# A change to a kernel

A Trainium2 kernel in raw Bass. Each change is traced through the code before it is run; then its result is given, and at the end why.

## The inputs

The reference program's inputs, by name, type and shape:

~~~text
x: float32 [3125, 48]
src: int32 [53125]
dst: int32 [53125]
edge_attr_40: float32 [53125, 40]
edge_weight: float32 [53125]
node_type_119: int32 [3125]
node_vec: float32 [3125]
L0_gnn_timestep: float32 [1]
L0_gnn_Wtm: float32 [128, 128]
L0_gnn_btm: float32 [128]
L0_gnn_W_in: float32 [48, 144]
L0_gnn_b_in: float32 [144]
L0_gnn_g_in: float32 [144]
L0_gnn_be_in: float32 [144]
L0_gnn_Wt1: float32 [128, 432]
L0_gnn_bt1: float32 [432]
L0_gnn_Wc1: float32 [144, 432]
L0_gnn_bc1: float32 [432]
L0_gnn_g1: float32 [432]
L0_gnn_be1: float32 [432]
L0_gnn_Wt2: float32 [128, 144]
L0_gnn_bt2: float32 [144]
L0_gnn_Wc2: float32 [432, 144]
L0_gnn_bc2: float32 [144]
L0_gnn_g2: float32 [144]
L0_gnn_be2: float32 [144]
L0_gnn_W_out: float32 [144, 48]
L0_gnn_b_out: float32 [48]
L0_gnn_g_out: float32 [48]
L0_gnn_be_out: float32 [48]
L1_gnn_W_self1: float32 [48, 48]
L1_gnn_W_neigh1: float32 [48, 48]
L1_gnn_b1: float32 [48]
L1_gnn_W_self2: float32 [48, 48]
L1_gnn_W_neigh2: float32 [48, 48]
L1_gnn_b2: float32 [48]
L3_gnn_W1: float32 [48, 40]
L3_gnn_b1: float32 [48]
L3_gnn_W2: float32 [48, 48]
L3_gnn_b2: float32 [48]
L3_gnn_emb: float32 [119, 32]
L3_gnn_adaptW: float32 [32, 32]
L3_gnn_gamma: float32 [48]
L3_gnn_beta: float32 [48]
~~~

## The kernel

This version passes the check below. Parts that the changes do not touch are left out, as marked.

~~~python
from contextlib import ExitStack
import numpy as np
import concourse.bass as bass
from concourse import mybir
F32 = mybir.dt.float32
F16 = mybir.dt.float16
I32 = mybir.dt.int32
ALU = mybir.AluOpType
ACT = mybir.ActivationFunctionType
AX = mybir.AxisListType.X
N, E, C, RBF, NEL, GD = 3125, 53125, 48, 40, 119, 32
P = 128
NT = -(-N // P)
NP = NT * P
TAIL = N - (NT - 1) * P
C3, C9 = 3 * C, 9 * C
C2P = 2 * C
EPS = 1e-5
LOW = 4096.0
WIN = 16
NWIN = -(-N // WIN)
NC = NWIN * WIN
CODE = 64
WCH = 4
NCHUNK = 4 * (-(-E // 512))
EP = NCHUNK * P
NB = NCHUNK // 4
QT = [6, 6, 6, 7]
QCOL = [0, 768, 1536, 2304]
QW = [768, 768, 768, NC - 2304]
QMAX = max(QW)
SW = 7 * P
M2, M3 = 4, 2
R2, R3 = C9 // M2, C3 // M3
# ... lines 35 to 42 stand in the diff
    return a, b, float(2 * np.pi - a - b)
def build(nc, d, out):
    with ExitStack() as ctx:
# ... lines 46 to 49 left out
        adj = sb("adj", [P, NT, NC], F16)
        big = sb("big", [P, 3600], F32)
        H = sb("H", [P, 7200], F16)
        S = sb("S", [P, 3, SW], F32)
        X = sb("X", [P, NT, C], F32)
        dinv_q = sb("dinv_q", [P, QMAX], F32)
        wreg = sb("wreg", [P, 1296], F32)
        bnst = sb("bnst", [P, M2, 8, 6], F32)
        mv = sb("mv", [P, M2, 2], F32)
        dinv = sb("dinv", [P, NT], F32)
        rdeg = sb("rdeg", [P, NT], F32)
        nvec = sb("nvec", [P, NT], F32)
        rtot = sb("rtot", [P, NT], F32)
        stat = sb("stat", [P, 2, NT], F32)
        sq = sb("sq", [P, C3], F32)
        comb = sb("comb", [P, C], F32)
        pidx = sb("pidx", [P, 1], F32)
        half = sb("half", [P, 1], F32)
        cols = sb("cols", [P, 31], F32)
# ... lines 69 to 72 left out
        ps = ctx.enter_context(nc.psum_tensor("ps", [P, 8, 512], F32))
        G_d = nc.dram_tensor("gate_edges", [NB, P, 4 * C], F32, kind="Internal").ap()
        E1_d = nc.dram_tensor("emb_src_edges", [NB, P, 4 * GD], F32, kind="Internal").ap()
        TN1_d = nc.dram_tensor("emb_nodes", [NP, GD], F32, kind="Internal").ap()
        HV_d = nc.dram_tensor("hv_nodes", [NP, HROW], F32, kind="Internal").ap()
# ... lines 78 to 83 stand in the diff
        hT = big[:, 1200:2400].rearrange("p (t f) -> p t f", f=C)
# ... lines 85 to 90 stand in the diff
        rst = big[:, 0:M2 * QMAX].rearrange("p (m w) -> p m w", w=QMAX)
        Sflat = S[:, :, :].rearrange("p a b -> p (a b)")
# ... lines 93 to 101 stand in the diff
        embT = wreg[0:GD, 704:704 + NEL]
        adaT = wreg[0:GD, 824:824 + GD]
# ... lines 104 to 133 left out
        cmp_w = Hf[0:104, 2320:2320 + NWIN * 4].rearrange("p (g w) -> p g w", g=4)
        attr = Sflat[0:RBF, 0:1024].rearrange("p (b e) -> p b e", b=2)
# ... lines 136 to 164 stand in the diff
                      ("bc2", M3), ("bt2", M3), ("g2", M3), ("be2", M3), ("tstep", 1)):
            CB[nm] = (at, w)
            at += w
        def col(nm, rows=P):
            a, w = CB[nm]
            return cols[0:rows, a:a + w]
        names = """in_small in_edges in_types in_x in_cw tables_tt tables_T t_onehot t_mm t_evac tn_stored
# ... lines 172 to 179 left out
            bn_mm bn_cent bn_sq bn_aff
# ... lines 181 to 188 stand in the diff
                self.eng, self.sem, self.n = eng, semaphore, 0
# ... lines 190 to 197 left out
        GROUPS = [1, 3, 3, 1, 1, 1, 1, 1]
        UNIT0 = [4 * sum(GROUPS[:i]) for i in range(9)]
        NODE_ORDER = {3: 0, 4: 1, 5: 2, 6: 3, 7: 4}
        FLIPS = [(x, list(range(y, min(y + 4, x + 1)))) for x in range(NT) for y in range(0, x + 1, 4)]
# ... lines 202 to 208 stand in the diff
                eng.wait_ge(s["n1_done"], sum(QT[:q + 1]))
# ... lines 210 to 213 left out
        def bc(ap, n):
            return ap.broadcast_to(n)
# ... lines 216 to 222 left out
        for nm, r in (("bc1", R2), ("bt1", R2), ("g1", R2), ("be1", R2),
                      ("bc2", R3), ("bt2", R3), ("g2", R3), ("be2", R3)):
            small.append((col(nm, r), d[nm]))
        @block.sync
        def _(sp):
# ... lines 228 to 237 left out
            sp.wait_ge(s["padz"], 1)
            def load_attr(b, par):
                sp.wait_ge(s["silu_done"], b + 1)
                sp.dma_start(attr[:, par, :], d["edge_attr"][:, bass.ds(b * 512, 512)]).then_inc(s[f"attr_in{par}"], 16)
            def store_gate(b, par):
                sp.wait_ge(s["g_evac"], b + 3)
                sp.dma_start(G_d[bass.ds(b, 1), :, :].rearrange("o p f -> (o p) f"), gst[:, par, :]).then_inc(s[f"gstored{par}"], 16)
            load_attr(0, 0)
# ... lines 246 to 252 stand in the diff
                sp.dma_start(o, i).then_inc(s["w0_in"], 16)
            with sp.Fori(0, NB // 2 - 1) as i:
# ... lines 255 to 318 left out
            sp.dma_start(lcw, d["edge_weight"]).then_inc(s["late_in"], 16)
            for q in range(4):
                sp.wait_ge(s["hv_ready"], q + 1)
                t0, t1 = 6 * q, 6 * q + QT[q]
                sp.dma_start(HV_d[P * t0:P * t1, 0:C].rearrange("(t p) f -> p t f", p=P), hT[:, t0:t1, :]).then_inc(s["hv_stored"], 16)
            sp.wait_ge(s["e1_st0"], 16 * NB)
            sp.wait_ge(s["e1_st1"], 16 * NB)
            def load_late(b, par):
# ... lines 327 to 341 stand in the diff
            step = Chain(pool, s["pool_step"])
            g.iota(pidx[:, :], [[0, 1]], base=0, channel_multiplier=1, allow_small_or_imprecise_dtypes=True).then_inc(s["consts"], 1)
            g.iota(iota16, [[1, P]], base=0, channel_multiplier=0, allow_small_or_imprecise_dtypes=True).then_inc(s["consts"], 1)
            g.iota(iota_w, [[CODE, NT], [1, WIN]], base=0, channel_multiplier=0, allow_small_or_imprecise_dtypes=True).then_inc(s["consts"], 1)
            g.memset(ones16, 1.0).then_inc(s["ones_ready"], 1)
            g.iota(wtab, [[WIN, NWIN]], base=0, channel_multiplier=0, allow_small_or_imprecise_dtypes=True).then_inc(s["consts"], 1)
            pool.wait_ge(s["consts"], 4)
# ... lines 349 to 360 left out
                pool.sem_inc(s["pool_passed"], 1)
                g.tensor_scalar(key[:, slot, 1, :, :], key[:, slot, 1, :, :], float(WIN), -1.0, ALU.min, ALU.max).then_inc(s["pool_step"], 1)
# ... lines 363 to 374 left out
                    pool.sem_inc(s["pool_passed"], 1)
# ... lines 376 to 382 left out
            def gather_batch(i, par, more=True):
                b = i * 2 + par
                pool.wait_ge(s[f"e1_in{par}"], i * 16 + 16)
                pool.sem_inc(s["pool_passed"], 1)
                first = isinstance(b, int) and b == 0
# ... lines 388 to 400 left out
                gather_batch(i, 1)
# ... lines 402 to 421 stand in the diff
            step = Chain(dve, s["dve_step"])
            dve.sem_inc(s["onehots_built"], 3)
            dve.sem_inc(s["g_evac"], 2)
            step(v.memset(w1t[:, C:P], 0.0))
            dve.wait_ge(s["consts"], 2)
# ... lines 427 to 476 left out
            def cutoff(wd, k, r, m, act_at):
# ... lines 478 to 486 left out
                step(v.tensor_scalar(r, r, 1.0, None, ALU.add))
# ... lines 488 to 499 stand in the diff
                v.tensor_copy(tn[:, 8 * j:8 * j + n, 0:2 * GD], ps[:, 4 + j, 0:64 * n].rearrange("p (t f) -> p t f", f=64)).then_inc(s["t_evac"], 1)
            def window_onehots(pair, slot, half_):
# ... lines 502 to 504 left out
                dve.wait_ge(s["win_done"], w + 1)
                for k in range(WCH):
                    v.tensor_scalar(mov[:, par, k, :], iota_w, key[:, slot, 0, half_, k:k + 1], None, ALU.is_equal)
                    last = v.tensor_scalar(sta[:, par, k, :], iota16, key[:, slot, 2, half_, k:k + 1], None, ALU.is_equal)
# ... lines 509 to 528 left out
            def sqrt_of(a, n, rows=P, meanwhile=()):
                nsq[0] += 1
                v.tensor_copy(sq[0:rows, 0:n], a).then_inc(s["var_ready"], 1)
# ... lines 532 to 538 stand in the diff
                out_h, tmp = out_h[:, t0:t1, :], tmp[:, t0:t1, :]
                mean, var = stat[:, 0, t0:t1], stat[:, 1, t0:t1]
                step(v.tensor_reduce(mean, src, AX, ALU.add))
                step(v.tensor_scalar(mean, mean, 1.0 / C, None, ALU.mult))
                step(v.tensor_tensor(out_h, src, bc(mean.unsqueeze(2), [P, n, C]), ALU.subtract))
                step(v.tensor_tensor(tmp, out_h, out_h, ALU.mult))
                step(v.tensor_reduce(var, tmp, AX, ALU.add))
                step(v.tensor_scalar(var, var, 1.0 / C, EPS, ALU.mult, ALU.add))
                sqrt_of(var, n, meanwhile=meanwhile)
                step(v.reciprocal(var, sq[:, 0:n]))
                scale = bc(var.unsqueeze(2), [P, n, C])
                if positive:
                    step(v.scalar_tensor_tensor(out_h, out_h, 0.0, scale, ALU.max, ALU.mult))
                else:
                    step(v.tensor_tensor(out_h, out_h, scale, ALU.mult))
# ... lines 554 to 592 left out
            def diagonal(op):
                for t in range(NT):
                    wd = min(P, NC - P * t)
                    i = v.tensor_tensor(adj[0:wd, t, P * t:P * t + wd], adj[0:wd, t, P * t:P * t + wd], ident16[0:wd, 0:wd], op)
                return i
# ... lines 598 to 606 left out
            def split(val, hview, scale=None, rest=None, relu=False, meanwhile=None):
                k = nsplit[0] = nsplit[0] + NPART
                k -= NPART
                rest = val if rest is None else rest
                def scaled(n):
                    if n == NPART:
                        return
                    a_, b_ = PARTS[n]
                    x_ = val[:, a_:b_, :]
                    if scale is None:
                        dve.sem_inc(s["h_scaled"], 1)
                    elif relu:
                        v.scalar_tensor_tensor(x_, x_, 0.0, bc(scale[:, a_:b_].unsqueeze(2), list(x_.shape)), ALU.max, ALU.mult).then_inc(s["h_scaled"], 1)
                    else:
                        v.tensor_tensor(x_, x_, bc(scale[:, a_:b_].unsqueeze(2), list(x_.shape)), ALU.mult).then_inc(s["h_scaled"], 1)
                scaled(0)
                for n, (a_, b_) in enumerate(PARTS):
                    scaled(n + 1)
                    if n == 0 and meanwhile is not None:
                        meanwhile()
                    if scale is not None:
                        dve.wait_ge(s["h_scaled"], k + n + 1)
                    dve.wait_ge(s["h_hi"], k + n + 1)
                    grouped = "p t (g f) -> p t g f"
                    v.tensor_tensor(rest[:, a_:b_, :].rearrange(grouped, f=C), val[:, a_:b_, :].rearrange(grouped, f=C), hview[:, a_:b_, :, 0, :],
                                    ALU.subtract).then_inc(s["h_res"], 1)
# ... lines 633 to 651 left out
            v.tensor_scalar(wreg[0:C2P, 0:C3], wreg[0:C2P, 0:C3], half[0:C2P, 0:1], None, ALU.mult).then_inc(s["w1_ready"], 1)
# ... lines 653 to 662 left out
            v.tensor_scalar(wreg[0:C2P, :], wreg[0:C2P, :], half[0:C2P, 0:1], None, ALU.mult).then_inc(s["w1_ready"], 1)
# ... lines 664 to 690 left out
            def fold(i, rows, m, F, gc, bc_, win):
# ... lines 692 to 713 left out
                dst = bigC3 if F == C3 else hA
# ... lines 715 to 724 left out
            ins.then_inc(s["w1_ready"], 1)
# ... lines 726 to 729 left out
# ... lines 730 to 741 stand in the diff
                step(v.tensor_tensor(hY[:, t0:t0 + n, :], hY[:, t0:t0 + n, :], bc(wreg[:, C3:C3 + C].unsqueeze(1), [P, n, C]), ALU.add))
            node_quarters(3, out_conv)
            dve.wait_ge(s["ident_in"], 16)
            diagonal(ALU.subtract).then_inc(s["adj_noi"], 1)
# ... lines 746 to 753 left out
            dve.sem_inc(s["w1_ready"], 1)
# ... lines 755 to 764 left out
            def sage(dst, relu):
                def fn(p_, t0, n):
                    a = hT[:, t0:t0 + n, :]
                    step(v.tensor_tensor(a, p_, bc(rdeg[:, t0:t0 + n].unsqueeze(2), [P, n, C]), ALU.mult))
                    step(v.tensor_tensor(a, a, hY[:, t0:t0 + n, :], ALU.add))
                    if relu:
                        step(v.tensor_scalar(dst[:, t0:t0 + n, :], a, 0.0, None, ALU.max))
                    else:
                        step(v.tensor_tensor(dst[:, t0:t0 + n, :], dst[:, t0:t0 + n, :], a, ALU.add))
# ... lines 774 to 781 left out
            def sage_end(p_, t0, n):
# ... lines 783 to 789 stand in the diff
                if not ys:
                    continue
                n, wx = len(ys), min(P, NC - P * x)
                src_ = ps[:, 4 + k % 4, 0:n * 64].bitcast(F16).rearrange("p (j c) -> p j c", j=n)[:, :, 0:wx]
# ... lines 794 to 864 stand in the diff
            act.sem_inc(s["silu_done"], 2)
            act.sem_inc(s["win_evac"], 2)
# ... lines 867 to 902 left out
            def sqrt_served(n, rows=P):
                nsq[0] += 1
                act.wait_ge(s["var_ready"], nsq[0])
                a.activation(sq[0:rows, 0:n], sq[0:rows, 0:n], ACT.Sqrt).then_inc(s["std_ready"], 1)
# ... lines 907 to 910 left out
            def split(val, hview, rest=None):
                k = nsplit[0]
                nsplit[0] += NPART
                rest = val if rest is None else rest
                def high(n):
                    if n == NPART:
                        return
                    a_, b_ = PARTS[n]
                    act.wait_ge(s["h_scaled"], k + n + 1)
                    a.activation(hview[:, a_:b_, :, 0, :], val[:, a_:b_, :].rearrange("p t (g f) -> p t g f", f=C), ACT.Copy).then_inc(s["h_hi"], 1)
                high(0)
                for n, (a_, b_) in enumerate(PARTS):
# ... lines 923 to 936 stand in the diff
            def bn_square(k, val, out_sq):
                for n, (a_, b_) in enumerate(PARTS):
                    act.wait_ge(s["bn_cent"], NPART * k + n + 1)
                    a.activation(out_sq[:, a_:b_, :], val[:, a_:b_, :], ACT.Square).then_inc(s["bn_sq"], 1)
                sqrt_served(val.shape[2])
            def relu_blocks(i, rows, m, bias):
                for q in range(4):
                    hw = QW[q] // 2
# ... lines 945 to 966 left out
            act.wait_ge(s["w1_ready"], 4)
# ... lines 968 to 971 left out
            evac_quarters(4)
            split(hA, H1, hT)
# ... lines 974 to 1012 stand in the diff
            for k in range(4):
                ins = mm(ps[0:1, 3, 0:NWIN], ones1[0:104, :], cmp_w[:, k, :], start=(k == 0), stop=(k == 3))
# ... lines 1015 to 1017 left out
            mm(ps[:, 0, 0:1], wtm, tw[:, 4:5], start=True, stop=True).then_inc(s["t_mm1"], 1)
# ... lines 1019 to 1198 left out
            feature_conv(1, R2, M2, wreg[:, :].rearrange("p (g f) -> p g f", g=3))
# ... lines 1200 to 1212 stand in the diff
                    spmm(i, q, 0, H1, (lambda: node_tiles(i, q - 1, wv)) if q else None)
                    if q == 0 and meanwhile is not None:
                        meanwhile()
                node_tiles(i, 3, wv)
# ... lines 1217 to 1243 left out
            for k, (x, ys) in enumerate(FLIPS):
# ... lines 1245 to 1251 left out
                for j, y in enumerate(ys):
                    if y != x:
                        nc.tensor.transpose(cols_[:, P * j:P * j + P], adj[:, x, P * y:P * y + P], id16)
                    ins = nc.tensor.transpose(rows_[0:wx, P * j:P * j + P], adj[:, y, P * x:P * x + wx], id16)
# ... lines 1256 to 1283 stand in the diff
    from concourse.bass_utils import run_bass_kernel_spmd as _run
    def arr(name):
        return np.asarray(x[name])
    def by_chunk(a, fill):
        full = np.full(EP, fill, a.dtype)
        full[:E] = a
        return np.ascontiguousarray(full.reshape(NCHUNK, P).T)
    def by_tile(a):
        full = np.zeros(NP, a.dtype)
# ... lines 1293 to 1304 left out
    ins = {
        "x": xp, "src": by_chunk(arr("src"), NP - 1), "dst": by_chunk(arr("dst"), NP - 1),
        "edge_attr": attr, "edge_weight": by_chunk(arr("edge_weight"), 0.0),
        "node_type": types, "node_vec": by_tile(arr("node_vec")),
        "freq": np.concatenate([freqs, freqs]), "timestep": arr(L0 + "timestep"),
        "Wtm": arr(L0 + "Wtm"), "btm": arr(L0 + "btm"), "W_in": arr(L0 + "W_in"), "b_in": arr(L0 + "b_in"),
# ... lines 1311 to 1319 left out
    for nm in ("bc1", "bt1", "g1", "be1"):
        ins[nm] = by_block(arr(L0 + nm), M2)
    for nm in ("bc2", "bt2", "g2", "be2"):
        ins[nm] = by_block(arr(L0 + nm), M3)
# ... lines 1324 to 1333 left out
~~~

## The check

Each version is built for the chip and then run in the instruction-level simulator with its race detector on. The run must end, and the outputs must be finite and agree with the reference within bounds. A version can fail by a data race, a semaphore race, a deadlock, NaN or inf, wrong values, a read of memory that it has not written, or a refusal by the build. The simulator fills memory that was never written with NaN and refuses most reads of bytes that still belong to an earlier tile.

## Change 1, to the kernel above

~~~diff
--- before.py
+++ after.py
@@ -35,8 +35,15 @@
 HALF = NC // 2
 SC = 7
 SCW = NC // SC
-HROW = C + GD + 2
+HROW = C + GD
 CA = C + 1
+SA = 4
+SB = NC // SA
+SH = SB // 2
+FG = 3
+FW = C // FG
+NTB = -(-SB // P)
+LB = 4
 def two_pi_parts():
     a = 6.28125
     b = float(np.float32(2 * np.pi - a))
@@ -78,6 +85,9 @@
         DI_d = nc.dram_tensor("dinv_row", [NP], F32, kind="Internal").ap()
         R2_d = nc.dram_tensor("relu2", [R2, M2, NC], F32, kind="Internal").ap()
         R3_d = nc.dram_tensor("relu3", [R3, M3, NC], F32, kind="Internal").ap()
+        XQ_d = nc.dram_tensor("x_nodes", [NP, C], F32, kind="Internal").ap()
+        HQ_d = nc.dram_tensor("h_nodes", [NP, C], F32, kind="Internal").ap()
+        TQ_d = nc.dram_tensor("tot_nodes", [NP], F32, kind="Internal").ap()
         ID_d = nc.dram_tensor("identity", [P, P], F16, kind="Internal").ap()
         bigC3 = big[:, :].rearrange("p (t f) -> p t f", f=C3)
         hA = big[:, 0:1200].rearrange("p (t f) -> p t f", f=C)
@@ -85,6 +95,8 @@
         hY = big[:, 2400:3600].rearrange("p (t f) -> p t f", f=C)
         H1 = H[:, 0:2400].rearrange("p (t g h f) -> p t g h f", g=1, h=2, f=C)
         H3 = H[:, :].rearrange("p (t g h f) -> p t g h f", g=3, h=2, f=C)
+        H98 = H[:, 0:NT * (C2P + 2)].rearrange("p (t m) -> p t m", m=C2P + 2)
+        H1n = H98[:, :, 0:C2P].rearrange("p t (g h f) -> p t g h f", g=1, f=C)
         Hf = H[:, :].bitcast(F32)
         HfC3 = Hf.rearrange("p (t f) -> p t f", f=C3)
         Hf1 = Hf[:, 0:1200].rearrange("p (t f) -> p t f", f=C)
@@ -93,9 +105,7 @@
         early = adj[:, :, :].rearrange("p a b -> p (a b)").bitcast(F32)
         typ = early[:, 0:NP].bitcast(I32)
         onehot_t = early[:, NP:2 * NP]
-        tn = early[:, 2 * NP:2 * NP + NT * 66].rearrange("p (t f) -> p t f", f=66)
-        nv_hi = early[:, 2 * NP + NT * 66:2 * NP + NT * 67].bitcast(F16)[:, 0:NT]
-        nv_lo = early[:, 2 * NP + NT * 67:2 * NP + NT * 68].bitcast(F16)[:, 0:NT]
+        tn = early[:, 2 * NP:2 * NP + NT * 64].rearrange("p (t f) -> p t f", f=64)
         wtm = wreg[:, 0:128]
         wt1 = wreg[:, 128:560]
         wt2 = wreg[:, 560:704]
@@ -136,29 +146,45 @@
         silu = Sflat[0:C + 1, 1024:2048].rearrange("p (b e) -> p b e", b=2)
         ones16 = dinv_q[:, 200:201].bitcast(F16)
         af = adj[:, :, :].rearrange("p a b -> p (a b)").bitcast(F32)
-        iota_n = adj[:, 0, :]
-        ohn = adj[:, 1:9, :].rearrange("p (b k) n -> p b k n", b=2)
-        o0 = 9 * NC // 2
-        ldst = Hf[:, 1200:1200 + NCHUNK].bitcast(I32)
-        lsrc_i = Hf[:, 1200 + NCHUNK:1200 + 2 * NCHUNK].bitcast(I32)
-        lsrc = Hf[:, 1200 + 2 * NCHUNK:1200 + 3 * NCHUNK]
-        lcw = Hf[:, 1200 + 3 * NCHUNK:1200 + 4 * NCHUNK]
-        cw_t = (Hf[:, 1200 + 4 * NCHUNK:1200 + 5 * NCHUNK], big[:, 2400:2400 + NCHUNK], big[:, 2400 + NCHUNK:2400 + 2 * NCHUNK])
-        o1 = o0
+        late0 = 1232
+        ldst = Hf[:, late0:late0 + NCHUNK].bitcast(I32)
+        lsrc_i = Hf[:, late0 + NCHUNK:late0 + 2 * NCHUNK].bitcast(I32)
+        lsrc = Hf[:, late0 + 2 * NCHUNK:late0 + 3 * NCHUNK]
+        lcw = Hf[:, late0 + 3 * NCHUNK:late0 + 4 * NCHUNK]
+        cw_t = (Hf[:, late0 + 4 * NCHUNK:late0 + 5 * NCHUNK], big[:, 2400:2400 + NCHUNK], big[:, 2400 + NCHUNK:2400 + 2 * NCHUNK])
+        lsa = dinv_q[:, 0:NCHUNK]
+        lsi = dinv_q[:, NCHUNK:2 * NCHUNK].bitcast(I32)
+        comb98 = wreg[0:C2P + 2, 416:416 + CA]
+        o1 = 0
         def late(words):
             nonlocal o1
             o1 += words
             return af[:, o1 - words:o1]
-        lg = late(8 * C).rearrange("p (b k f) -> p b k f", b=2, k=4)
-        le = late(8 * GD).rearrange("p (b k f) -> p b k f", b=2, k=4)
-        lh = late(8 * HROW).rearrange("p (b k f) -> p b k f", b=2, k=4)
-        ldot = late(8 * GD).rearrange("p (b k f) -> p b k f", b=2, k=4)
-        la = late(8).rearrange("p (b k) -> p b k", b=2)
-        lm = late(8 * C).rearrange("p (b k f) -> p b k f", b=2, k=4)
-        lmh = late(8 * CA).bitcast(F16).rearrange("p (b k h f) -> p b k h f", b=2, k=4, h=2)
-        lix = late(8).bitcast(I32).rearrange("p (b k) -> p b k", b=2)
-        aggS = late(NP)
-        combA = wreg[0:2 * CA, 0:CA]
+        iota_b = late(SB // 2).bitcast(F16)
+        amask = late(NCHUNK * SA // 2).bitcast(F16).rearrange("p (c a) -> p c a", a=SA)
+        ohn = late(LB * 4 * SB // 2).bitcast(F16).rearrange("p (b k n) -> p b k n", b=LB, k=4)
+        mst = late(LB * 4 * SA * C).bitcast(F16).rearrange("p (b k m a) -> p b k m a", b=LB, k=4, a=SA)
+        hl = late(LB * 4 * C).bitcast(F16).rearrange("p (b k m) -> p b k m", b=LB, k=4)
+        lg = late(LB * 4 * C).rearrange("p (b k f) -> p b k f", b=LB, k=4)
+        le = late(LB * 4 * GD).rearrange("p (b k f) -> p b k f", b=LB, k=4)
+        lh = late(LB * 4 * HROW).rearrange("p (b k f) -> p b k f", b=LB, k=4)
+        ldot = late(LB * 4 * GD).rearrange("p (b k f) -> p b k f", b=LB, k=4)
+        la = late(LB * 4).rearrange("p (b k) -> p b k", b=LB)
+        lm = late(LB * 4 * C).rearrange("p (b k f) -> p b k f", b=LB, k=4)
+        aggS = late(FG * SB).rearrange("p (g n) -> p g n", g=FG)
+        combG = late(FG * SA * C).rearrange("p (g a f) -> p g a f", g=FG, a=SA)
+        combT = late(FG * SA * C).rearrange("p (g a f) -> p g a f", g=FG, a=SA)
+        NQ = NTB * SA
+        xq = late(NQ * C).rearrange("p (t f) -> p t f", f=C)
+        hq = late(NQ * C).rearrange("p (t f) -> p t f", f=C)
+        eq = late(NQ * C).rearrange("p (t f) -> p t f", f=C)
+        wq = late(NQ * C).rearrange("p (t f) -> p t f", f=C)
+        totq = late(NQ)
+        statq = late(2 * NQ).rearrange("p (a t) -> p a t", a=2)
+        pa_col, pf_col, ph_col, tmp_col = (cols[:, k:k + 1] for k in range(4))
+        int_col = cols[:, 4:5].bitcast(I32)
+        int_src = cols[:, 5:6].bitcast(I32)
+        t98 = cols[0:C2P + 2, 6:7]
         CB = {}
         at = 0
         for nm, w in (("btm", 1), ("freq", 1), ("bc1", M2), ("bt1", M2), ("g1", M2), ("be1", M2),
@@ -181,8 +207,8 @@
             w0_in w1_in w1_ready w2_in w3_in w4_in w6_in fold_t fold_mm fold_w ring0 ring1 ring2 ring3
             cv_done cv_evac tr_done tr_evac self_done self_evac
             ident_ready ident_kept ident_in flip_done flip_evac flip_cols adj_i adj_noi adj_t e1_in0 e1_in1 e1_got0 e1_got1 e1_st0 e1_st1
-            hv_ready hv_stored late_in l_in0 l_in1 l_got0 l_got1 l_msg l_hi l_res l_lo l_oh l_mm
-            agg_evac agg_mm out_ready out_done padz""".split()
+            hv_ready hv_stored late_in l_in0 l_in1 l_in2 l_in3 l_got0 l_got1 l_got2 l_got3 l_msg l_hi l_lo l_oh l_sc l_mm
+            mask_ready late_step xq_kept xq_in agg_even agg_odd agg_mm out_ready out_done padz""".split()
         s = {n: sem(n) for n in names}
         class Chain:
             def __init__(self, eng, semaphore):
@@ -202,7 +228,7 @@
         FLIP_COLS = [sum(any(y != x for y in ys) for x, ys in FLIPS[:k + 1]) for k in range(len(FLIPS))]
         PARTS = [(t, min(t + 5, NT)) for t in range(0, NT, 5)]
         NPART = len(PARTS)
-        ENDS = [(0, 10, 7), (10, 20, 0), (20, NT, 1)]
+        ENDS = [(0, 2, 6, 1), (2, 4, 0, 2), (4, NTB, 1, 2)]
         FE0 = {1: 0, 2: 4 * 2 * M2}
         def quarter_used(eng, i, q):
             if i == 0:
@@ -246,7 +272,7 @@
             load_attr(1, 1)
             sp.wait_ge(s["t_evac"], 4)
             sp.dma_start(TN1_d.rearrange("(t p) f -> p t f", p=P), tn[:, :, 0:GD]).then_inc(s["tn_stored"], 16)
-            sp.dma_start(HV_d[:, C:HROW].rearrange("(t p) f -> p t f", p=P), tn[:, :, GD:2 * GD + 2]).then_inc(s["tn_stored"], 16)
+            sp.dma_start(HV_d[:, C:HROW].rearrange("(t p) f -> p t f", p=P), tn[:, :, GD:2 * GD]).then_inc(s["tn_stored"], 16)
             w = wreg
             for o, i in ((w[0:C, 0:C3], d["W_in"]), (w[C:C2P, 0:C3], d["W_in"]), (w[:, C3:2 * C3], pb("b_in")),
                          (w[:, 2 * C3:3 * C3], pb("g_in")), (w[:, 3 * C3:4 * C3], pb("be_in"))):
@@ -327,15 +353,32 @@
                 sp.wait_ge(s["l_msg"], b + 1)
                 sp.dma_start(lg[:, par, :, :].rearrange("p k f -> p (k f)"), G_d[bass.ds(b, 1), :, :].rearrange("o p f -> (o p) f")).then_inc(s[f"l_in{par}"], 16)
                 sp.dma_start(le[:, par, :, :].rearrange("p k f -> p (k f)"), E1_d[bass.ds(b, 1), :, :].rearrange("o p f -> (o p) f")).then_inc(s[f"l_in{par}"], 16)
-            with sp.Fori(0, NB // 2) as i:
-                load_late(i * 2, 0)
-                load_late(i * 2 + 1, 1)
-            for j, (t0, t1, _bank) in enumerate(ENDS):
+            for b in range(LB):
+                load_late(b, b)
+            sp.dma_start(XQ_d[0:NP, :].rearrange("(t p) f -> p t f", p=P), X[:, :, :]).then_inc(s["xq_kept"], 16)
+            sp.dma_start(HQ_d[0:NP, :].rearrange("(t p) f -> p t f", p=P), hA).then_inc(s["xq_kept"], 16)
+            sp.dma_start(TQ_d[0:NP].rearrange("(t p) -> p t", p=P), rtot[:, :], allow_slow_non_contiguous=True).then_inc(s["xq_kept"], 16)
+            with sp.Fori(1, NB // LB) as i:
+                for par in range(LB):
+                    load_late(i * LB + par, par)
+            sp.wait_ge(s["xq_kept"], 48)
+            for r0, t0, t1, n in ((0, 0, NTB - 1, P), (P * SA * (NTB - 1), NTB - 1, NTB, (NP - P * SA * (NTB - 1)) // SA)):
+                r1, q0, q1 = r0 + (t1 - t0) * n * SA, SA * t0, SA * t1
+                for o, i in ((xq, XQ_d), (hq, HQ_d)):
+                    sp.dma_start(o[0:n, q0:q1, :].rearrange("p (t a) f -> p t (a f)", a=SA), i[r0:r1, :].rearrange("(t p a) f -> p t (a f)", p=n, a=SA)).then_inc(s["xq_in"], 16)
+                sp.dma_start(totq[0:n, q0:q1].rearrange("p (t a) -> p t a", a=SA), TQ_d[r0:r1].rearrange("(t p a) -> p t a", p=n, a=SA)).then_inc(s["xq_in"], 16)
+            def rows_of(t, parts):
+                return out[P * SA * t:P * SA * t + SA * parts, :].rearrange("(p a) f -> p (a f)", a=SA)
+            for j, (t0, t1, _bank, _step) in enumerate(ENDS):
                 sp.wait_ge(s["out_ready"], j + 1)
-                full = min(t1, NT - 1)
-                sp.dma_start(out[P * t0:P * full, :].rearrange("(t p) f -> p t f", p=P), X[:, t0:full, :]).then_inc(s["out_done"], 16)
-            sp.dma_start(out[P * (NT - 1):N, :], X[0:TAIL, NT - 1, :]).then_inc(s["out_done"], 16)
-            sp.wait_ge(s["out_done"], 16 * (len(ENDS) + 1))
+                for t in range(t0, t1):
+                    n = min(P, (N - P * SA * t) // SA)
+                    sp.dma_start(rows_of(t, n), xq[0:n, SA * t:SA * t + SA, :].rearrange("p a f -> p (a f)")).then_inc(s["out_done"], 16)
+            whole = (N // SA) * SA
+            pw = (whole - P * SA * (NTB - 1)) // SA
+            sp.dma_start(out[whole:N, :].rearrange("(o a) f -> o (a f)", o=1),
+                         xq[pw:pw + 1, SA * (NTB - 1):SA * (NTB - 1) + N - whole, :].rearrange("p a f -> p (a f)")).then_inc(s["out_done"], 16)
+            sp.wait_ge(s["out_done"], 16 * (NTB + 1))
         @block.gpsimd
         def _(pool):
             g = nc.gpsimd
@@ -402,20 +445,21 @@
             gather_batch(NB // 2 - 1, 0, more=False)
             gather_batch(NB // 2 - 1, 1, more=False)
             pool.wait_ge(s["spmm_done"], UNIT0[8])
-            g.iota(iota_n, [[1, NC]], base=-(NC // 2), channel_multiplier=0, allow_small_or_imprecise_dtypes=True).then_inc(s["consts"], 1)
+            g.iota(iota_b, [[1, SB]], base=0, channel_multiplier=0, allow_small_or_imprecise_dtypes=True).then_inc(s["consts"], 1)
+            g.iota(combG, [[-FW, FG], [0, SA], [1, C]], base=0, channel_multiplier=0, allow_small_or_imprecise_dtypes=True)
+            g.iota(combT, [[0, FG], [1, SA], [0, C]], base=0, channel_multiplier=0, allow_small_or_imprecise_dtypes=True).then_inc(s["consts"], 1)
+            pool.wait_ge(s["late_step"], 1)
+            for a_ in range(SA):
+                ins = g.tensor_scalar(amask[:, :, a_], lsa, float(a_), None, ALU.is_equal)
+            ins.then_inc(s["mask_ready"], 1)
             pool.wait_ge(s["hv_stored"], 64)
             pool.wait_ge(s["late_in"], 48)
-            def gather_dst(b, par):
-                pool.wait_ge(s["l_hi"], b + 1)
-                g.tensor_copy(lix[:, par, :], ldst[:, bass.ds(b * 4, 4)]).then_inc(s["pool_step"], 1)
-                pool.wait_ge(s["pool_step"], b + (NWIN + 1))
-                pool.sem_inc(s["pool_passed"], 1)
+            for b in range(NB):
+                pool.wait_ge(s["l_msg"], b + 1)
                 for k in range(4):
-                    g.indirect_dma_start(out=lh[:, par, k, :], out_offset=None, in_=HV_d,
-                                         in_offset=bass.IndirectOffsetOnAxis(ap=lix[:, par, k:k + 1], axis=0)).then_inc(s[f"l_got{par}"], 16)
-            with pool.Fori(0, NB // 2) as i:
-                gather_dst(i * 2, 0)
-                gather_dst(i * 2 + 1, 1)
+                    c = b * 4 + k
+                    g.indirect_dma_start(out=lh[:, b % LB, k, :], out_offset=None, in_=HV_d,
+                                         in_offset=bass.IndirectOffsetOnAxis(ap=ldst[:, c:c + 1], axis=0)).then_inc(s[f"l_got{b % LB}"], 16)
         @block.vector
         def _(dve):
             v = nc.vector
@@ -488,12 +532,6 @@
                 step(v.tensor_tensor(wd, r, m, ALU.mult))
             cutoff(cw, Sflat[:, 0:NCHUNK], Sflat[:, NCHUNK:2 * NCHUNK], Sflat[:, 2 * NCHUNK:3 * NCHUNK], 2)
             v.memset(silu[:, :, :], 1.0).then_inc(s["padz"], 1)
-            step(v.tensor_copy(nv_hi, nvec[:, :]))
-            step(v.tensor_tensor(tn[:, :, 2 * GD + 1], nvec[:, :], nv_hi, ALU.subtract))
-            step(v.tensor_scalar(tn[:, :, 2 * GD + 1], tn[:, :, 2 * GD + 1], LOW, None, ALU.mult))
-            v.tensor_copy(nv_lo, tn[:, :, 2 * GD + 1])
-            step(v.tensor_copy(tn[:, :, 2 * GD], nv_hi))
-            step(v.tensor_copy(tn[:, :, 2 * GD + 1], nv_lo))
             for j in range(4):
                 n = min(8, NT - 8 * j)
                 dve.wait_ge(s["t_mm"], j + 1)
@@ -532,7 +570,7 @@
                 for b in meanwhile:
                     gate_out(b, b % 2, b // 2)
                 dve.wait_ge(s["std_ready"], nsq[0])
-            def layernorm(out_h, tmp, positive=True, src=None, meanwhile=(), tiles=(0, NT)):
+            def layernorm(out_h, tmp, positive=True, src=None, meanwhile=(), tiles=(0, NT), stat=stat):
                 t0, t1 = tiles
                 n = t1 - t0
                 src = (X[:, :, :] if src is None else src)[:, t0:t1, :]
@@ -730,12 +768,12 @@
             split(hA, H1, dinv)
             step(v.memset(wreg[:, 288:416], 1.0))
             v.memset(Sflat[:, :], 0.0).then_inc(s["w1_ready"], 1)
-            def node_quarters(i, fn):
+            def node_quarters(i, fn, width=C):
                 for q in range(4):
                     k = 4 * NODE_ORDER[i] + q
                     dve.wait_ge(s["nq_done"], k + 1)
                     n, t0 = QT[q], 6 * q
-                    fn(ps[:, 4 + q % 2, 0:n * C].rearrange("p (t f) -> p t f", f=C), t0, n)
+                    fn(ps[:, 4 + q % 2, 0:n * width].rearrange("p (t f) -> p t f", f=width), t0, n)
                     dve.sem_inc(s["nq_evac"], 1)
             def out_conv(p_, t0, n):
                 step(v.tensor_tensor(hY[:, t0:t0 + n, :], p_, bc(dinv[:, t0:t0 + n].unsqueeze(2), [P, n, C]), ALU.mult))
@@ -783,7 +821,14 @@
                 sage(X, False)(p_, t0, n)
                 layernorm(hA, hT, tiles=(t0, t0 + n))
             node_quarters(5, sage_end)
-            split(hA, H1, dinv)
+            step(v.tensor_copy(H98[:, :, C2P], nvec[:, :]))
+            step(v.tensor_tensor(stat[:, 0, :], nvec[:, :], H98[:, :, C2P], ALU.subtract))
+            v.tensor_scalar(H98[:, :, C2P + 1], stat[:, 0, :], LOW, None, ALU.mult)
+            split(hA, H1n, dinv, rest=hT)
+            step(v.tensor_scalar(t98, pidx[0:C2P + 2, :], float(C2P + 1), 1.0 / LOW, ALU.is_equal, ALU.mult))
+            step(v.tensor_scalar(comb98[:, C:CA], pidx[0:C2P + 2, :], float(C2P), None, ALU.is_equal))
+            step(v.tensor_tensor(comb98[:, C:CA], comb98[:, C:CA], t98, ALU.add))
+            v.tensor_copy(comb98[:, 0:C], comb[0:C2P + 2, :]).then_inc(s["w1_ready"], 1)
             for k, (x, ys) in enumerate(FLIPS):
                 dve.wait_ge(s["flip_done"], k + 1)
                 ys = [y for y in ys if y != x]
@@ -794,71 +839,104 @@
                 v.tensor_copy(adj[:, ys[0]:ys[0] + n, P * x:P * x + wx], src_).then_inc(s["flip_cols"], 1)
             dve.wait_ge(s["flip_cols"], FLIP_COLS[-1])
             dve.wait_ge(s["flip_evac"], len(FLIPS))
-            diagonal(ALU.add).then_inc(s["adj_t"], 1)
-            def light(dst, add):
-                def fn(p_, t0, n):
-                    a = hT[:, t0:t0 + n, :]
-                    step(v.tensor_tensor(a, p_, bc(dinv[:, t0:t0 + n].unsqueeze(2), [P, n, C]), ALU.mult))
-                    if add:
-                        step(v.tensor_tensor(dst[:, t0:t0 + n, :], dst[:, t0:t0 + n, :], a, ALU.add))
-                    else:
-                        step(v.tensor_copy(dst[:, t0:t0 + n, :], a))
-                return fn
-            node_quarters(6, light(hA, False))
-            split(hA, H1, dinv)
+            dve.sem_inc(s["adj_t"], 1)
+            def light_first(p_, t0, n):
+                a, scale = hT[:, t0:t0 + n, :], bc(dinv[:, t0:t0 + n].unsqueeze(2), [P, n, C])
+                v.tensor_copy(rtot[:, t0:t0 + n], p_[:, :, C])
+                step(v.tensor_tensor(a, p_[:, :, 0:C], hA[:, t0:t0 + n, :], ALU.add))
+                step(v.tensor_tensor(hA[:, t0:t0 + n, :], a, scale, ALU.mult))
+            def light_second(p_, t0, n):
+                a, scale = hT[:, t0:t0 + n, :], bc(dinv[:, t0:t0 + n].unsqueeze(2), [P, n, C])
+                step(v.tensor_tensor(a, p_, hA[:, t0:t0 + n, :], ALU.add))
+                step(v.tensor_tensor(a, a, scale, ALU.mult))
+                step(v.tensor_tensor(X[:, t0:t0 + n, :], X[:, t0:t0 + n, :], a, ALU.add))
+            node_quarters(6, light_first, CA)
+            split(hA, H1, dinv, rest=hT)
             dve.wait_ge(s["late_in"], 48)
+            step(v.tensor_scalar(lsi, lsrc_i, SA - 1, None, ALU.bitwise_and))
+            v.tensor_copy(lsa, lsi).then_inc(s["late_step"], 1)
             cutoff(lcw, *cw_t, 3)
-            step(v.tensor_copy(lsrc, lsrc_i))
-            step(v.tensor_scalar(lsrc, lsrc, float(-(NC // 2)), None, ALU.add))
-            step(v.scalar_tensor_tensor(combA, wreg[0:2 * CA, 288 + CA:288 + 2 * CA], 1.0 / LOW, wreg[0:2 * CA, 288:288 + CA], ALU.mult, ALU.add))
+            step(v.tensor_scalar(lsi, lsrc_i, 2, None, ALU.arith_shift_right))
+            step(v.tensor_copy(lsrc, lsi))
+            step(v.tensor_scalar(rdeg[:, :], nvec[:, :], LOW, None, ALU.mult))
+            step(v.tensor_copy(int_src, pidx[:, :]))
+            step(v.tensor_scalar(int_col, int_src, SA - 1, None, ALU.bitwise_and))
+            step(v.tensor_copy(pa_col, int_col))
+            step(v.tensor_scalar(int_col, int_src, 2, FW - 1, ALU.arith_shift_right, ALU.bitwise_and))
+            step(v.tensor_copy(pf_col, int_col))
+            step(v.tensor_scalar(int_col, int_src, 6, None, ALU.arith_shift_right))
+            step(v.tensor_copy(ph_col, int_col))
+            step(v.tensor_scalar(ph_col, ph_col, 1.0 / LOW - 1.0, 1.0, ALU.mult, ALU.add))
             def light_end(p_, t0, n):
-                light(X, True)(p_, t0, n)
+                light_second(p_, t0, n)
                 layernorm(hA, hT, tiles=(t0, t0 + n))
-                v.tensor_tensor(hT[:, t0:t0 + n, :], hA[:, t0:t0 + n, :], bc(nvec[:, t0:t0 + n].unsqueeze(2), [P, n, C]), ALU.mult).then_inc(s["hv_ready"], 1)
+                v.tensor_tensor(hT[:, t0:t0 + n, :], hA[:, t0:t0 + n, :], bc(rdeg[:, t0:t0 + n].unsqueeze(2), [P, n, C]), ALU.mult).then_inc(s["hv_ready"], 1)
             node_quarters(7, light_end)
-            dve.wait_ge(s["consts"], 5)
-            v.memset(aggS[0:2 * CA, NC:NP], 0.0)
-            dve.sem_inc(s["l_msg"], 2)
-            dve.sem_inc(s["l_res"], 2)
+            dve.wait_ge(s["consts"], 6)
+            dve.wait_ge(s["mask_ready"], 1)
+            dve.sem_inc(s["l_msg"], LB)
+            dve.sem_inc(s["l_sc"], LB)
             base = step.n
-            def message(b, par):
-                dve.wait_ge(s[f"l_in{par}"], (b - par) * 16 + 32)
-                dve.wait_ge(s[f"l_got{par}"], (b - par) * 32 + 64)
+            def one_hot(b, par, k):
+                return v.tensor_scalar(ohn[:, par, k, :], iota_b, lsrc[:, bass.ds(b * 4 + k, 1)], None, ALU.is_equal)
+            def spread(b, par):
+                dve.wait_ge(s["l_lo"], b + 1)
+                v.tensor_tensor(mst[:, par, :, :, :], bc(hl[:, par, :, :].unsqueeze(3), [P, 4, C2P, SA]),
+                                bc(amask[:, bass.ds(b * 4, 4), :].unsqueeze(2), [P, 4, C2P, SA]), ALU.mult).then_inc(s["l_sc"], 1)
+            def message(b, par, before=True):
+                dve.wait_ge(s[f"l_in{par}"], (b - par) * 8 + 32)
+                dve.wait_ge(s[f"l_got{par}"], (b - par) * 16 + 64)
                 n0 = b * 4 + base
                 v.tensor_tensor(ldot[:, par, :, :], le[:, par, :, :], lh[:, par, :, C:C + GD], ALU.mult).then_inc(s["dve_step"], 1)
                 dve.wait_ge(s["l_mm"], b + 1)
-                v.tensor_scalar(ohn[:, par, 0, :], iota_n, lsrc[:, bass.ds(b * 4, 1)], None, ALU.is_equal)
+                one_hot(b, par, 0)
                 dve.wait_ge(s["dve_step"], n0 + 1)
                 v.tensor_reduce(la[:, par, :], ldot[:, par, :, :], AX, ALU.add).then_inc(s["dve_step"], 1)
-                v.tensor_scalar(ohn[:, par, 1, :], iota_n, lsrc[:, bass.ds(b * 4 + 1, 1)], None, ALU.is_equal)
+                one_hot(b, par, 1)
                 dve.wait_ge(s["dve_step"], n0 + 2)
                 v.tensor_tensor(la[:, par, :], la[:, par, :], lcw[:, bass.ds(b * 4, 4)], ALU.mult).then_inc(s["dve_step"], 1)
+                one_hot(b, par, 2)
                 dve.wait_ge(s["dve_step"], n0 + 3)
                 v.tensor_tensor(lm[:, par, :, :], lg[:, par, :, :], bc(la[:, par, :].unsqueeze(2), [P, 4, C]), ALU.add).then_inc(s["dve_step"], 1)
+                one_hot(b, par, 3).then_inc(s["l_oh"], 1)
                 dve.wait_ge(s["dve_step"], n0 + 4)
                 v.tensor_tensor(lm[:, par, :, :], lm[:, par, :, :], lh[:, par, :, 0:C], ALU.mult).then_inc(s["l_msg"], 1)
-                v.tensor_scalar(ohn[:, par, 2, :], iota_n, lsrc[:, bass.ds(b * 4 + 2, 1)], None, ALU.is_equal)
-                dve.wait_ge(s["l_hi"], b + 3)
-                v.tensor_tensor(lm[:, par, :, :], lm[:, par, :, :], lmh[:, par, :, 0, 0:C], ALU.subtract).then_inc(s["l_res"], 1)
-                v.tensor_scalar(ohn[:, par, 3, :], iota_n, lsrc[:, bass.ds(b * 4 + 3, 1)], None, ALU.is_equal).then_inc(s["l_oh"], 1)
-            with dve.Fori(0, NB // 2) as i:
-                message(i * 2, 0)
-                message(i * 2 + 1, 1)
+                if before:
+                    spread(b - 1, (par - 1) % LB)
+                dve.wait_ge(s["l_hi"], b + 1)
+                parts = hl[:, par, :, :].rearrange("p k (g h f) -> p (k g) h f", h=2, f=FW)
+                v.scalar_tensor_tensor(parts[:, :, 1, :], parts[:, :, 0, :], -LOW, lm[:, par, :, :].rearrange("p k (g f) -> p (k g) f", f=FW),
+                                       ALU.mult, ALU.add).then_inc(s["l_lo"], 1)
+            for par in range(LB):
+                message(par, par, par > 0)
+            with dve.Fori(1, NB // LB) as i:
+                for par in range(LB):
+                    message(i * LB + par, par)
+            spread(NB - 1, LB - 1)
             step.n = base + 4 * NB
+            step(v.tensor_scalar(combG, combG, pf_col, ph_col, ALU.is_equal, ALU.mult))
+            step(v.tensor_scalar(combT, combT, pa_col, None, ALU.is_equal))
+            v.tensor_tensor(combG, combG, combT, ALU.mult).then_inc(s["late_step"], 1)
+            dve.wait_ge(s["xq_in"], 96)
+            step(v.tensor_scalar(totq, totq, 1e-8, None, ALU.max))
+            step(v.reciprocal(totq, totq))
             dve.wait_ge(s["w6_in"], 32)
-            for j, (t0, t1, bank) in enumerate(ENDS):
-                n = t1 - t0
+            dve.wait_ge(s["l_mm"], NB + LB)
+            for g_ in range(FG):
+                v.tensor_copy(aggS[:, g_, SH:SB], ps[:, 2 * g_ + 1, 0:SH]).then_inc(s["agg_odd"], 1)
+            for j, (t0, t1, bank, stride) in enumerate(ENDS):
+                n, q0, q1 = SA * (t1 - t0), SA * t0, SA * t1
                 dve.wait_ge(s["agg_mm"], j + 1)
-                agg = ps[:, bank, 0:n * CA].rearrange("p (t f) -> p t f", f=CA)
-                tot, x_, y_ = rtot[:, t0:t1], hT[:, t0:t1, :], hY[:, t0:t1, :]
-                step(v.tensor_scalar(tot, agg[:, :, C], 1e-8, None, ALU.max))
-                step(v.reciprocal(tot, tot))
-                step(v.tensor_tensor(x_, agg[:, :, 0:C], bc(tot.unsqueeze(2), [P, n, C]), ALU.mult))
-                step(v.tensor_tensor(x_, x_, hA[:, t0:t1, :], ALU.add))
-                layernorm(hY, hA, positive=False, src=hT, tiles=(t0, t1))
+                x_, y_ = eq[:, q0:q1, :], wq[:, q0:q1, :]
+                for t in range(t0, t1):
+                    ins = v.tensor_tensor(eq[:, SA * t:SA * t + SA, :], ps[:, bank + stride * (t - t0), 0:SA * C].rearrange("p (a f) -> p a f", f=C),
+                                          bc(totq[:, SA * t:SA * t + SA].unsqueeze(2), [P, SA, C]), ALU.mult)
+                step(ins)
+                step(v.tensor_tensor(x_, x_, hq[:, q0:q1, :], ALU.add))
+                layernorm(wq, hq, positive=False, src=eq, tiles=(q0, q1), stat=statq)
                 step(v.tensor_tensor(y_, y_, bc(wreg[:, 512:512 + C].unsqueeze(1), [P, n, C]), ALU.mult))
                 step(v.tensor_tensor(y_, y_, bc(wreg[:, 512 + C:512 + 2 * C].unsqueeze(1), [P, n, C]), ALU.add))
-                v.tensor_tensor(X[:, t0:t1, :], X[:, t0:t1, :], y_, ALU.add).then_inc(s["out_ready"], 1)
+                v.tensor_tensor(xq[:, q0:q1, :], xq[:, q0:q1, :], y_, ALU.add).then_inc(s["out_ready"], 1)
         @block.scalar
         def _(act):
             a = nc.scalar
@@ -923,14 +1001,14 @@
                     high(n + 1)
                     act.wait_ge(s["h_res"], k + n + 1)
                     a.activation(hview[:, a_:b_, :, 1, :], rest[:, a_:b_, :].rearrange("p t (g f) -> p t g f", f=C), ACT.Copy, scale=LOW).then_inc(s["h_ready"], 1)
-            def evac_quarters(i, serve=None):
+            def evac_quarters(i, serve=None, rows=C2P):
                 for q in range(4):
                     u = UNIT0[i] + q
                     act.wait_ge(s["spmm_done"], u + 1)
                     if q >= 2:
                         quarter_used(act, i, q - 2)
                     bank, hw = 2 * (u % 2), QW[q] // 2
-                    a.activation(S[0:C2P, q % 2, 0:QW[q]].rearrange("p (c w) -> p c w", c=2), ps[0:C2P, bank:bank + 2, 0:hw],
+                    a.activation(S[0:rows, q % 2, 0:QW[q]].rearrange("p (c w) -> p c w", c=2), ps[0:rows, bank:bank + 2, 0:hw],
                                  ACT.Copy).then_inc(s["spmm_evac"], 1)
                     if serve and q:
                         serve(QT[q - 1])
@@ -974,39 +1052,36 @@
             sqrt_served(NT)
             evac_quarters(5, sqrt_served)
             sqrt_served(QT[3])
-            split(hA, H1)
+            split(hA, H1n, hT)
             for k, (x, ys) in enumerate(FLIPS):
                 act.wait_ge(s["flip_done"], k + 1)
                 wx = min(P, NC - P * x)
                 w = min(P * len(ys), NC - P * ys[0])
                 a.activation(adj[0:wx, x, P * ys[0]:P * ys[0] + w], ps[0:wx, k % 4, 0:256].bitcast(F16)[:, 0:w],
                              ACT.Copy).then_inc(s["flip_evac"], 1)
-            evac_quarters(6)
-            split(hA, H1)
+            evac_quarters(6, rows=C2P + 2)
+            split(hA, H1, hT)
             act.wait_ge(s["cw_ready"], 2)
             a.activation(cw_t[1], cw_t[1], ACT.Sin).then_inc(s["t_emb"], 1)
             evac_quarters(7, sqrt_served)
             sqrt_served(QT[3])
-            act.sem_inc(s["l_hi"], 2)
-            def parts(b, par):
-                act.wait_ge(s["l_msg"], b + 3)
-                act.wait_ge(s["l_mm"], b + 1)
-                a.activation(lmh[:, par, :, :, C], lh[:, par, :, C + GD:HROW], ACT.Copy)
-                a.activation(lmh[:, par, :, 0, 0:C], lm[:, par, :, :], ACT.Copy).then_inc(s["l_hi"], 1)
-                act.wait_ge(s["l_res"], b + 3)
-                a.activation(lmh[:, par, :, 1, 0:C], lm[:, par, :, :], ACT.Copy, scale=LOW).then_inc(s["l_lo"], 1)
-            with act.Fori(0, NB // 2) as i:
-                parts(i * 2, 0)
-                parts(i * 2 + 1, 1)
-            act.wait_ge(s["l_mm"], NB + 2)
-            for c in range(SC):
-                a.activation(aggS[0:2 * CA, c * SCW:(c + 1) * SCW], ps[0:2 * CA, c, 0:SCW], ACT.Copy).then_inc(s["agg_evac"], 1)
-            for t0, t1, _bank in ENDS:
-                sqrt_served(t1 - t0)
+            def high_part(b, par):
+                act.wait_ge(s["l_msg"], b + LB + 1)
+                act.wait_ge(s["l_sc"], b + 1)
+                a.activation(hl[:, par, :, :].rearrange("p k (g h f) -> p (k g) h f", h=2, f=FW)[:, :, 0, :],
+                             lm[:, par, :, :].rearrange("p k (g f) -> p (k g) f", f=FW), ACT.Copy, scale=1.0 / LOW).then_inc(s["l_hi"], 1)
+            with act.Fori(0, NB // LB) as i:
+                for par in range(LB):
+                    high_part(i * LB + par, par)
+            act.wait_ge(s["l_mm"], NB + LB)
+            for g_ in range(FG):
+                a.activation(aggS[:, g_, 0:SH], ps[:, 2 * g_, 0:SH], ACT.Copy).then_inc(s["agg_even"], 1)
+            for t0, t1, _bank, _step in ENDS:
+                sqrt_served(SA * (t1 - t0))
         @block.tensor
         def _(pe):
             mm = nc.tensor.matmul
-            for nm, n in (("win_done", 2), ("gate_done", 2), ("l_mm", 2)):
+            for nm, n in (("win_done", 2), ("gate_done", 2), ("l_mm", LB)):
                 pe.sem_inc(s[nm], n)
             pe.wait_ge(s["c0_cmp"], 4)
             pe.wait_ge(s["ones_row"], 1)
@@ -1200,13 +1275,13 @@
             folded(1, R2, M2, C3)
             feature_conv(2, R3, M3, wreg[:, 720:1152].rearrange("p (g f) -> p g f", g=3))
             folded(2, R3, M3, C)
-            def node_tiles(i, q, wv):
+            def node_tiles(i, q, wv, rows=C2P, width=C):
                 k = 4 * NODE_ORDER[i] + q
                 pe.wait_ge(s["spmm_evac"], UNIT0[i] + q + 1)
                 if k >= 2:
                     pe.wait_ge(s["nq_evac"], k - 1)
                 for j in range(QT[q]):
-                    ins = mm(ps[:, 4 + q % 2, C * j:C * j + C], S[0:C2P, q % 2, P * j:P * j + P], wv, start=True, stop=True)
+                    ins = mm(ps[:, 4 + q % 2, width * j:width * j + width], S[0:rows, q % 2, P * j:P * j + P], wv, start=True, stop=True)
                 ins.then_inc(s["nq_done"], 1)
             def node_conv(i, wv, meanwhile=None):
                 for q in range(4):
@@ -1256,28 +1331,51 @@
                 ins.then_inc(s["flip_done"], 1)
             pe.wait_ge(s["flip_evac"], len(FLIPS))
             pe.wait_ge(s["adj_t"], 1)
-            node_conv(6, comb[0:C2P, :])
+            pe.wait_ge(s["w1_ready"], 6)
+            def spmm_with_tot(q, midway=None):
+                u = UNIT0[6] + q
+                pe.wait_ge(s["spmm_evac"], u - 1)
+                bank, hw = 2 * (u % 2), QW[q] // 2
+                for t in range(NT):
+                    if q == 0 and t % 5 == 0:
+                        pe.wait_ge(s["h_ready"], NPART * 6 + t // 5 + 1)
+                    if t == 10 and midway is not None:
+                        midway()
+                    for c in range(2):
+                        ins = mm(ps[0:C2P + 2, bank + c, 0:hw], H98[:, t, :], adj[:, t, QCOL[q] + c * hw:QCOL[q] + (c + 1) * hw],
+                                 start=(t == 0), stop=(t == NT - 1))
+                ins.then_inc(s["spmm_done"], 1)
+            for q in range(4):
+                spmm_with_tot(q, (lambda: node_tiles(6, q - 1, comb98, C2P + 2, CA)) if q else None)
+            node_tiles(6, 3, comb98, C2P + 2, CA)
             node_conv(7, comb[0:C2P, :])
-            def scatter(b, par, first, last):
+            def scatter(b, par, first=False, last=False):
                 pe.wait_ge(s["l_oh"], b + 1)
-                pe.wait_ge(s["l_lo"], b + 1)
+                pe.wait_ge(s["l_sc"], b + LB + 1)
                 for k in range(4):
-                    for c in range(SC):
-                        ins = mm(ps[0:2 * CA, c, 0:SCW], lmh[:, par, k, :, :].rearrange("p h f -> p (h f)"), ohn[:, par, k, c * SCW:(c + 1) * SCW],
-                                 start=(first and k == 0), stop=(last and k == 3))
+                    for g_ in range(FG):
+                        for c in range(2):
+                            ins = mm(ps[:, 2 * g_ + c, 0:SH], mst[:, par, k, 2 * FW * g_:2 * FW * (g_ + 1), :].rearrange("p m a -> p (m a)"), ohn[:, par, k, c * SH:(c + 1) * SH],
+                                     start=(first and k == 0), stop=(last and k == 3))
                 ins.then_inc(s["l_mm"], 1)
             pe.wait_ge(s["nq_evac"], 20)
-            scatter(0, 0, True, False)
-            scatter(1, 1, False, False)
-            with pe.Fori(1, NB // 2 - 1) as i:
-                scatter(i * 2, 0, False, False)
-                scatter(i * 2 + 1, 1, False, False)
-            scatter(NB - 2, 0, False, False)
-            scatter(NB - 1, 1, False, True)
-            for t0, t1, bank in ENDS:
+            for par in range(LB):
+                scatter(par, par, first=(par == 0))
+            with pe.Fori(1, NB // LB - 1) as i:
+                for par in range(LB):
+                    scatter(i * LB + par, par)
+            for par in range(LB):
+                scatter(NB - LB + par, par, last=(par == LB - 1))
+            pe.wait_ge(s["late_step"], 2)
+            for t0, t1, bank, stride in ENDS:
                 for t in range(t0, t1):
-                    pe.wait_ge(s["agg_evac"], -(-min(P * (t + 1), NC) // SCW))
-                    ins = mm(ps[:, bank, CA * (t - t0):CA * (t - t0) + CA], aggS[0:2 * CA, P * t:P * t + P], combA, start=True, stop=True)
+                    n = min(P, SB - P * t)
+                    for g_ in range(FG):
+                        pe.wait_ge(s["agg_even"], g_ + 1)
+                        if P * t + n > SH:
+                            pe.wait_ge(s["agg_odd"], g_ + 1)
+                        ins = mm(ps[0:n, bank + stride * (t - t0), 0:SA * C], aggS[:, g_, P * t:P * t + n],
+                                 combG[:, g_, :, :].rearrange("p a f -> p (a f)"), start=(g_ == 0), stop=(g_ == FG - 1))
                 ins.then_inc(s["agg_mm"], 1)
 def kernel(**x):
     import concourse.bacc as _bacc
~~~

### Trace

1. The diff in order.
 - Constants: HROW 82 to 80; SA=4, SB=784, SH=392, FG=3, FW=16, NTB=7, LB=4.
 - DRAM: XQ_d, HQ_d and TQ_d are new.
 - `H98`/`H1n` views of H; `tn` shrinks to 64 wide.
 - Late layout: `late0`=1232, `lsa`/`lsi` in dinv_q, `comb98` in wreg, `late` restarts at adj word 0, scalars in `cols`.
 - Semaphore names and ENDS change.
 - SP: load_late over 4 slots, node stores and reloads, output by rows of 4.
 - Pool: iotas, `amask`, unrolled gathers.
 - DVE: no re-added diagonal; light_first/second; message and spread; ends.
 - ACT: evac rows, high_part, agg_even.
 - PE: spmm_with_tot, scatter on banks 0-5, ends on banks 6,7 / 0,2 / 1,3,5.

2. Space. `adj` has 25*3136/2 = 39200 words. The late sum is 392+832+6272+3072+768+768+512+1280+512+16+768+2352+576+576+5376+28+56 = 24156, which fits. H98 takes 25*98 = 2450 halves = 1225 words, below late0=1232, so late DMAs into `ldst` cannot touch it. The last late word is 1232+5*416 = 3312 of 3600. lsa and lsi fill 832 = QMAX exactly.

3. Does dropping the diagonal change the values? The flips transpose an adjacency without I. The identity term is restored algebraically. ACT's split also takes hT as rest, so both sides agree.

4. The total. Columns 96 and 97 of H98 hold nvec high and LOW*residual. comb98 column 48 is 1 at row 96 and 1/LOW at row 97, which reconstructs it. Width 49 times 7 tiles is 343 of 512 columns. Rows 96-97 of S beyond column 832 come from `v.memset(Sflat[:, :], 0.0)`, on all partitions. comb98 columns 0:48 copy `comb[0:98]`; rows 96-97 must be zero. The lines that build `comb` (declared [P, C]) are left out, so this stays a residual risk.

5. Ordering of H98. The C2P+1 write carries no increment, but `w1_ready` is incremented by a later instruction of the same in-order Vector queue, and PE waits for 6. Visible increments are 651, 662, 724, the Sflat memset, `dve.sem_inc(s["w1_ready"], 1)` and the new one: six. Any further one would lie in left-out lines.

6. spmm_with_tot. For u=UNIT0[6]+q it waits spmm_evac at u-1, meaning unit u-2, the last unit on that bank pair, is evacuated. The lambda over q is called within its own trip.

7. Message pipeline, slots b%4. l_msg starts at 4. b=0: load waits 1, gather waits 1, both met. b=4: both wait 5, which message(0) supplies at its final read of lg and lh. l_in waits `(b - par) * 8 + 32`: 32, then 64; l_got: 64, then 128, the full counts of all DMAs on that slot. Since the next use of a slot is issued only after l_msg, two batches never share a count, which is the hazard the Trainium skill describes in DMA: Bandwidth & Descriptors.

8. Could hl be overwritten early? high_part(b) waits l_sc b+1; initial 4 plus spread(b-4) gives b+1. It waits l_msg b+5, supplied by message(b). The low half waits l_hi b+1, and spread waits l_lo b+1. lm is rewritten at b+4, after l_hi and l_lo of b were waited on DVE. mst and ohn: message(b) waits l_mm b+1, i.e. scatter(b-4); spread(b-1) runs after message(b-1) waited l_mm b. All closed.

9. Is there a cycle? scatter(b-4) needs l_sc b+1 from spread(b-4), issued in message(b-3), before message(b) waits. high_part(b) needs spread(b-4) as well. The last, b=103, is followed by `spread(NB - 1, LB - 1)`. dve_step has 4 increments per message, matching `n0 = b*4 + base`. l_mm ends at 108 = NB+LB. No cycle.

10. Scaling. rdeg = nvec*LOW makes lh, hence lm, LOW times true. hi = lm/LOW, low = lm - LOW*hi, weights 1 and 1/LOW. Row p = h*64+f*4+a within a group; pa = p&3, pf = (p>>2)&15, ph = p>>6; ph_col gives 1 or 1/LOW. combG's iota is f-16g, equal to pf only for the right column. Padded edges have src 3199>>2 = 799, outside 784, so no match.

11. Operand legality. spread uses three free dims per operand, [4,96,4]; the outputs of lm and hl merge to (k g). PSUM outputs are 392 fp32 per bank, one bank per matmul. Pool touches SBUF only.

12. Pool. `consts` goes 4, 5, 6; DVE waits 6. The iotas wait spmm_done 48, so adj is dead. amask waits late_step 1, set by DVE between stages 6 and 7; mask_ready precedes any spread. `ldst` follows late_in 48.

13. Node round trip. SP stores X, hA and rtot after load_late has passed l_msg, released after the last layernorm's step waits. xq_kept 48 = 3 DMAs. Reload: tiles 0-5 take rows 0-3071, the second takes n=32, rows 3072-3199; six DMAs, 96.

14. Tile 6: matmul n=16, while DVE reads all 128 partitions of bank 5. Are rows 16+ unwritten? Scatter wrote all 128 rows of bank 5, so they are finite. totq, hq and xq partitions 32+ keep old adjacency bytes, written earlier at tiles well below the partial last one; count patterns read as finite fp32. These rows never leave: output uses 13 rows plus row 13 for node 3124. out_done is 8 DMAs = 16*(NTB+1).

15. Bank conflicts at the end. ACT reads even banks, DVE odd ones, after l_mm 108. PE writes banks 0,2 after agg_even reached 3 and banks 1,3,5 after agg_odd 3 (already waited at tile 3). DVE then reads 6,7 while PE writes others. The Trainium skill's PSUM page makes same-bank access by two engines the danger, and none is left.

16. Layernorm ends: 8, 8, 12 square roots, `sqrt_served(SA * (t1 - t0))` matches. sq is 144 wide.

17. Weighing: every changed buffer has a visible closing wait. The riskiest access is comb rows 96-97, decided by left-out lines; next, wreg 416:465 and w1_ready's count. Among what is printed, the hl slot reuse looks riskiest and `act.wait_ge(s["l_sc"], b + 1)` closes it. The forecast is a pass.

Verdict before the run: it passes the check (chance of passing: 73 in 100).

### Result

The version passed the check. It also gave the right result on a Trainium2 chip.

## Why change 1 passed

A near version failed with a data race:

~~~text
RaceCondition: Single-core race (core 0)
READ(adj) without proper synchronization with prior op WRITE(adj) which is DVE instruction #3543, but this READ is only synchronized with DVE instructions through #3540.
Prior Instruction I-4331 : DVE TensorTensor wait:S[dve_step]>=657 out=[dt.float32@adj_set+17544:[[39200, 128], [1, 576]]] in=[dt.float32@adj_set+17544:[[39200, 128], [1, 576]], dt.float32@adj_set+18120:[[39200, 128], [1, 576]]] op=AluOpType.mult  update:S[dve_step]++1
[cut]
~~~

From that version to this one:

~~~diff
--- before.py
+++ after.py
@@ -917,5 +917,5 @@
             step(v.tensor_scalar(combG, combG, pf_col, ph_col, ALU.is_equal, ALU.mult))
             step(v.tensor_scalar(combT, combT, pa_col, None, ALU.is_equal))
-            step(v.tensor_tensor(combG, combG, combT, ALU.mult))
+            v.tensor_tensor(combG, combG, combT, ALU.mult).then_inc(s["late_step"], 1)
             dve.wait_ge(s["xq_in"], 96)
             step(v.tensor_scalar(totq, totq, 1e-8, None, ALU.max))
@@ -1367,4 +1367,5 @@
             for par in range(LB):
                 scatter(NB - LB + par, par, last=(par == LB - 1))
+            pe.wait_ge(s["late_step"], 2)
             for t0, t1, bank, stride in ENDS:
                 for t in range(t0, t1):
~~~

The easiest break is `combG`. DVE finishes it with `v.tensor_tensor(combG, combG, combT, ALU.mult).then_inc(s["late_step"], 1)`, and PE reads it as the moving operand of the end matmuls. `pe.wait_ge(s["late_step"], 2)` before the ENDS loop keeps it right: the first count comes from `v.tensor_copy(lsa, lsi)`, the second only from this multiply.

The near version used a plain `step`, which orders DVE alone, and had no PE wait. Its message names the writer: output at adj_set+17544, 576 words, which is `combG` by the sum of the `late` sizes, with `combT` at +18120. The reader is cut; likely it is the first end matmul. The other waits did not cover it. Scatter's `l_sc` wait reaches only `spread(NB - 1, LB - 1)`; the three DVE instructions that follow are the two compares and the multiply, which fits #3540 and #3543. Tiles 0 to 2 wait on `agg_even`, which ACT raises without waiting for the multiply. `agg_odd`, raised by DVE after it, is first waited at tile 3, since 512 exceeds SH = 392.

The rule: engines synchronise only through semaphores, so PE needs a wait reaching the producer. It comes from the Trainium skill's architecture page, and the message reports it broken. The chip run was right as well.

The trace in hindsight. The forecast was right. Steps 7 to 9 decided most of it: the slot counts of `l_msg`, `l_in`, `l_got`, `l_sc` and `l_mm` recount correctly, as do 24156 words, 48 units, 96 and 108. Step 5's line numbers are each one too low: the printed increments stand at 652, 663 and 725, and the lines it names are left out; its count of six stands. The gap is `combG`: step 10 checks its values and step 15 the banks, but no step follows DVE's multiply to PE's read or quotes `pe.wait_ge(s["late_step"], 2)`; step 12 uses only the first count. Step 17's "every changed buffer has a visible closing wait" was therefore not shown for `combG`. Step 4 (rows 96-97 of `comb`), step 5 (no further `w1_ready` increment) and step 6 (six earlier splits) rested on left-out lines; the pass settles them for this run.

To carry over. When one engine builds a constant operand late for another engine's closing matmuls, find the wait that reaches its last write before the first read, and check whether waits that would cover it come only in later trips.
